# A change to a kernel

A Trainium2 kernel in raw Bass. Each change is traced through the code before it is run; then its result is given, and at the end why.

## The inputs

The reference program's inputs, by name, type and shape:

~~~text
x: float32 [6250, 256]
src: int32 [200000]
dst: int32 [200000]
edge_weight: float32 [200000]
L0_gnn_W1: float32 [256, 256]
L0_gnn_W2: float32 [256, 256]
L0_mix_wq: float32 [256, 256]
L0_mix_wk: float32 [256, 256]
L0_mix_wv: float32 [256, 256]
L0_mix_wo: float32 [256, 256]
L0_mix_bo: float32 [256]
L0_mix_ln_k_g: float32 [64]
L0_mix_ln_k_b: float32 [64]
L0_mix_ln_v_g: float32 [64]
L0_mix_ln_v_b: float32 [64]
L0_ffn_gate_w: float32 [256, 16]
L0_ffn_gate_b: float32 [16]
L0_ffn_w1: float32 [16, 256, 512]
L0_ffn_b1: float32 [16, 512]
L0_ffn_w2: float32 [16, 512, 256]
L0_ffn_b2: float32 [16, 256]
L0_ffn_gamma: float32 [256]
L0_ffn_beta: float32 [256]
~~~

## The kernel

This version passes the check below. Parts that the changes do not touch are left out, as marked.

~~~python
from contextlib import ExitStack
import concourse.bass as bass
from concourse import mybir
F32 = mybir.dt.float32
I32 = mybir.dt.int32
ALU = mybir.AluOpType
ACT = mybir.ActivationFunctionType
AX = mybir.AxisListType
P = 128
N = 6250
D = 256
E = 200000
T = -(-N // P)
# ... lines 14 to 24 left out
CT = 7
NC = T // CT
assert NC * CT == T and T % 2 == 1 and ST % 2 == 1
QT = 4
QK = 6
Q = P // QT
UG = QT * QK
GU = 32
HK = 3
HB = 3
# ... lines 35 to 42 stand in the diff
DC = NU * KB
NCH = C0 + DC + 6
EP = NCH * P
CG = 1
DG = NCH // 2
# ... lines 48 to 54 stand in the diff
FR = NCH // FG
FSTEPS = 2 * (FR * T + 1)
MMP = 99
MMC = NCH // MMP
assert EP >= E and 2 * DG == NCH and MMP * MMC == NCH and FR * FG == NCH
# ... lines 60 to 66 stand in the diff
    def link(self, ins):
        ins.then_inc(self.sem, 1)
        self.n += 1
        self.eng.wait_ge(self.sem, self.at + self.n)
    def post(self, ins):
        ins.then_inc(self.sem, 1)
        self.n += 1
    def until(self, back):
        self.eng.wait_ge(self.sem, self.at + (self.n - back))
    def turn(self, i, per):
        self.at = self.base + i * per
        self.n = 0
    def enter(self):
        self.base = self.at + self.n
    def leave(self, turns, per):
        assert self.n == per, self.n
        self.at, self.n = self.base + turns * per, 0
# ... lines 84 to 98 left out
def wait_from(eng, sem, value):
    if not isinstance(value, int) or value > 0:
        eng.wait_ge(sem, value)
def cols(a, start, n):
    return a[:, start:start + n] if isinstance(start, int) else a[:, bass.ds(start, n)]
def gps_layer(nc, x, src_t, dst_t, dst_g, wt_t, w1t, gw2, wq, wkv_t, wo_t, bo, kv_g, kv_b,
              gate_w, gate_b, w1, b1_t, w2, b2, gamma, beta, out):
    with ExitStack() as ctx:
        def sb(name, shape, dt=F32):
            return ctx.enter_context(nc.sbuf_tensor(name, shape, dt))
        def sem(name):
            return ctx.enter_context(nc.semaphore(name))
        def dram(name, shape, dt=F32):
            return nc.dram_tensor(name, shape, dt, kind="Internal").ap()
        sums = ctx.enter_context(nc.psum_tensor("sums", [P, 1024], F32))
        bank = [sums[:, 0:512], sums[:, 512:1024]]
        bank += [ctx.enter_context(nc.psum_tensor(f"bank{n}", [P, 512], F32))[:] for n in range(2, 8)]
        bld, app, plg, pld = [bank[2], bank[3], bank[5]], bank[4], bank[6], bank[7]
# ... lines 117 to 122 stand in the diff
        eo_d = dram("eo_d", [2 * NP, D])
        t0s = sb("t0s", [P, T * D])
# ... lines 125 to 134 stand in the diff
        fcol = sb("fcol", [1, FR + 1], I32)
        flo = sb("flo", [1, 2], I32)
        t0_i = sb("t0_i", [P, GU + NU], I32)
        drow = sb("drow", [P, 2, GU + NU])
        hots = sb("hots", [P, HB * HK * P])
        hot = [hots[:, k * P:(k + 1) * P] for k in range(FG)]
        hoth = [hots[:, b * HK * P:(b + 1) * HK * P].rearrange("p (k j q) -> p k j q", k=HK, q=Q) for b in range(HB)]
# ... lines 142 to 144 left out
        fsrc = sb("fsrc", [P, FG], I32)
        fdst = sb("fdst", [P, FG], I32)
        fwt = sb("fwt", [P, FG])
        drelf = sb("drelf", [P, FG])
# ... lines 149 to 151 left out
        iota_n = sb("iota_n", [P, P])
# ... lines 153 to 165 left out
        dk0 = sb("dk0", [P, GU + NU])
        reg = sb("reg", [P, 6])
        slab = pa[:, 0:T * P]
        slab3 = slab.rearrange("p (s q) -> p s q", q=P)
        gath = [pa[:, T * P + k * D:T * P + (k + 1) * D] for k in range(SLOTS)]
# ... lines 171 to 179 stand in the diff
        dsti = t1s[:, 0:NCH].bitcast(I32)
        srcd = t1s[:, NCH:NCH + DC].bitcast(I32)
        g0 = T * P
        ext = pa[:, g0:g0 + 2 * NCH].bitcast(I32).rearrange("p (c m) -> p c m", m=2)
        bp = pa[:, g0 + 3200:g0 + 3200 + DC]
        src_i = pa[:, g0 + 4040:g0 + 4040 + DC].bitcast(I32)
        exc = build[:, 0:DC]
        dtmp = build[:, 850:850 + NU]
# ... lines 188 to 191 left out
        gmn = pa[0:1, g0 + 3200:g0 + 3200 + 2 * FR].bitcast(I32).rearrange("o (m g) -> o m g", m=2)
        cnt = build[0:1, 1250:1251 + FR]
        one_row = build[0:1, 1650:1651 + FR]
        cum = build[0:1, 2050:2051 + FR]
        wkv = build[:, 0:1024].rearrange("p (a n) -> p a n", a=2)
        kvg, kvb = build[:, 1024:1536], build[:, 1536:2048]
# ... lines 198 to 213 stand in the diff
        xnr = [pa[:, 1024 + b * D:1024 + (b + 1) * D] for b in range(XR)]
        xT4 = [pa[:, 2048 + b * 512:2560 + b * 512] for b in range(2)]
        x1s = [pa[:, 3072 + b * D:3072 + (b + 1) * D] for b in range(XR)]
        yT = [pa[:, 4096 + b * D:4096 + (b + 1) * D].rearrange("p (a q) -> p a q", a=2) for b in range(2)]
        yk = pa[:, 7240:7240 + YR * RW].rearrange("p (q w) -> p q w", w=RW)
        y3 = t1s[:, 0:T * RW].rearrange("p (q w) -> p q w", w=RW)
# ... lines 220 to 233 left out
        iota_x = iota_n[:, 0:X]
# ... lines 235 to 238 left out
        pidx = [sb(f"pidx{b}", [P, CT, 2], I32) for b in range(2)]
# ... lines 240 to 251 left out
        eplc = [sb(f"eplc{b}", [P, 1], I32) for b in range(2)]
# ... lines 253 to 257 left out
        nt_i = build[:, 3260:3276].bitcast(I32)
# ... lines 259 to 262 left out
        eid = build[0:1, 3360:3360 + ST].bitcast(I32)
        erow = build[0:1, 3480:3480 + ST].bitcast(I32)
        eraw = build[0:1, 3600:3600 + 2 * ST].rearrange("o (m s) -> o m s", m=2)
        ends = build[0:1, 3840:3856].bitcast(I32)
        pairs = build[0:1, 3856:3857].bitcast(I32)
        s_wt = sem("s_wt"); s_wl = sem("s_wl"); s_pool = sem("s_pool"); s_pc = sem("s_pc"); s_dve = sem("s_dve")
        s_x = [sem(f"s_x{c}") for c in range(NC)]; s_xv = sem("s_xv"); s_xs = sem("s_xs"); s_xr = sem("s_xr")
        s_xn = sem("s_xn"); s_xst = sem("s_xst"); s_dst = sem("s_dst")
        s_sch = sem("s_sch"); s_sch_st = sem("s_sch_st"); s_sch_ld = sem("s_sch_ld"); s_tab = sem("s_tab")
# ... lines 272 to 277 stand in the diff
        s_he = sem("s_he"); s_hm = sem("s_hm"); s_hu = sem("s_hu"); s_acc = sem("s_acc"); s_h1 = sem("s_h1"); s_acc2 = sem("s_acc2")
        s_fi = sem("s_fi"); s_fg = sem("s_fg"); s_fd = sem("s_fd"); s_fo = sem("s_fo"); s_fm = sem("s_fm"); s_fe = sem("s_fe")
        s_m_ld = [sem(f"s_m_ld{b}") for b in range(2)]; s_m_tp = sem("s_m_tp"); s_m_xT = sem("s_m_xT")
        s_m_mm = sem("s_m_mm"); s_m_sq = sem("s_m_sq"); s_m_var = sem("s_m_var"); s_m_sd = sem("s_m_sd")
        s_m_r = sem("s_m_r"); s_m_kvn = sem("s_m_kvn"); s_m_acc = sem("s_m_acc"); s_wkv = sem("s_wkv")
        s_d_in = [sem(f"s_d_in{b}") for b in range(XR)]
        s_d_tp = sem("s_d_tp"); s_d_oT = sem("s_d_oT"); s_d_mm = sem("s_d_mm"); s_d_x1 = sem("s_d_x1")
        s_d_var = sem("s_d_var"); s_d_sd = sem("s_d_sd"); s_d_rs = sem("s_d_rs"); s_d_y = sem("s_d_y")
        s_kept = sem("s_kept"); s_d_yt = sem("s_d_yt"); s_d_yT = sem("s_d_yT"); s_d_lg = sem("s_d_lg")
        s_r_mask = sem("s_r_mask"); s_r_mm = sem("s_r_mm"); s_r_turn = sem("s_r_turn"); s_sc = [sem(f"s_sc{b}") for b in range(YR)]
        s_r_all = sem("s_r_all"); s_ends = sem("s_ends"); s_zs = sem("s_zs"); s_exp = sem("s_exp"); s_blank = sem("s_blank")
        s_e_w1 = [sem(f"s_e_w1{b}") for b in range(2)]; s_e_w2 = [sem(f"s_e_w2{b}") for b in range(2)]
        s_e_x = [sem(f"s_e_x{b}") for b in range(2)]
        s_e_tp = sem("s_e_tp"); s_e_yT = sem("s_e_yT"); s_eid = sem("s_eid"); s_pd = sem("s_pd")
        s_e_h = sem("s_e_h"); s_e_hT = sem("s_e_hT"); s_e_o = sem("s_e_o"); s_e_ev = sem("s_e_ev")
        s_e_st = [sem(f"s_e_st{b}") for b in range(2)]
        s_f_ld = [sem(f"s_f_ld{b}") for b in range(FS)]; s_f_xb = sem("s_f_xb"); s_f_ln = sem("s_f_ln")
        s_f_var = sem("s_f_var"); s_f_r = sem("s_f_r"); s_f_sd = sem("s_f_sd")
        s_f_out = sem("s_f_out"); s_f_st = [sem(f"s_f_st{b}") for b in range(FS)]
# ... lines 297 to 299 left out
        def first_row(eng):
            return (eng.value_load(flo[0:1, 0:1], min_val=0, max_val=FR),
                    eng.value_load(flo[0:1, 1:2], min_val=1, max_val=FR + 1))
        def row_of(first, j):
            return nc.s_assert_within(first + j, 0, FR, skip_runtime_bounds_check_because="the rows end with the last")
        def row_steps(eng, r):
            return (eng.value_load(cols(fst, r, 1), min_val=0, max_val=FSTEPS),
                    eng.value_load(cols(fst, r + 1, 1), min_val=1, max_val=FSTEPS))
        def total(eng):
            return eng.value_load(fst[0:1, FR + 1:FR + 2], min_val=1, max_val=FSTEPS)
        def window_of(eng, q):
            return eng.value_load(t0_i[0:1, q:q + 1], min_val=0, max_val=T - 2)
        SLOT1 = (("m", 4), ("m", 11), ("m", 18), ("m", 25), ("p", 0), ("p", 2), ("p", 4), ("p", 5))
        SLOT2 = (("p", 0), ("p", 1), ("p", 2), ("p", 3), ("p", 4), ("p", 5), ("p", 6), ("p", 3))
        def steps_at(i, where, n, layer):
# ... lines 315 to 327 stand in the diff
                (wo_s, wo_t.rearrange("(a p) n -> p a n", p=P)), (bo_s, bo.partition_broadcast(P)),
                (bet, beta.partition_broadcast(P)), (gam, gamma.partition_broadcast(P)),
                (gw, gate_w.rearrange("(a p) n -> p a n", p=P)), (gb, gate_b.partition_broadcast(P))]
        def tails(eng, half):
            for e in range(half, X, 2):
                end = eng.value_load(ends[0:1, e:e + 1], min_val=e * REG, max_val=e * REG + NP)
                eng.dma_start(ys_d[bass.ds(end, P), :], blank).then_inc(s_zs, 16)
        def half_of(eng):
            return eng.value_load(pairs[0:1, 0:1], min_val=NP // P - 1, max_val=ST // 2 - 1) + 1
        def expert(eng, i):
            return eng.value_load(cols(eid, i, 1), min_val=0, max_val=X)
# ... lines 339 to 344 left out
        def w1_load(eng, e, b):
            def load(e):
                eng.dma_start(we1[b], w1[bass.ds(e, 1), :, :].rearrange("o (a p) f -> p (o a) f", p=P)
                              ).then_inc(s_e_w1[b], 16)
                eng.dma_start(be1[b], b1_t[bass.ds(e, 1), :, :].rearrange("o p a -> p (o a)")
                              ).then_inc(s_e_w1[b], 16)
            new_expert(eng, e, s_e_w1[b], load)
        def w2_load(eng, e, b):
            def load(e):
                eng.dma_start(we2[b], w2[bass.ds(e, 1), :, :].rearrange("o (a p) f -> p (o a) f", p=P)
                              ).then_inc(s_e_w2[b], 16)
                eng.dma_start(be2[b], b2[bass.ds(e, 1), :].rearrange("o d -> (o d)").partition_broadcast(P)
# ... lines 357 to 360 left out
        def _(sp):
# ... lines 362 to 369 left out
            sp.dma_start(sched_d.rearrange("(p c) m -> p c m", c=MMC), mnmx[:]).then_inc(s_sch_st, 16)
            sp.wait_ge(s_sch_st, 16)
            sp.dma_start(ext, sched_d.rearrange("c m -> (c m)").partition_broadcast(P)
                         .rearrange("p (c m) -> p c m", m=2)).then_inc(s_sch_ld, 16)
# ... lines 374 to 381 stand in the diff
            for c in range(NC):
                sp.dma_start(block_rows(h1_d, c), block_sb(t1s, c)).then_inc(s_h1, 16)
            for to, given in late:
                sp.dma_start(to, given).then_inc(s_wl, 16)
# ... lines 386 to 390 left out
            for p in range(CT):
                sp.wait_ge(s_slab[p], 16 * NU)
                sp.wait_ge(s_ap, CT * NU)
                slab_load(0, p)
            for i in range(NU):
                for p in range(CT):
                    sp.wait_ge(s_ap, i * CT + CT * NU + p + 1)
                    if i < NU - 1:
# ... lines 399 to 428 left out
            def slot_row(i):
                return sp.value_load(cols(erow, i, 1), min_val=0, max_val=X * REG + (X - 2) * P)
            def y_load(row, b):
                sp.dma_start(ys[b], ys_d[bass.ds(row, P), :]).then_inc(s_e_x[b], 16)
# ... lines 433 to 455 left out
        def _(pool):
            pool.iota(iota_n[:], [[1, P]], base=0, channel_multiplier=0,
# ... lines 458 to 462 left out
            pool.iota(iotaw.rearrange("p (s w) -> p s w", w=W), [[1, T], [T, W]], base=0, channel_multiplier=0,
                      allow_small_or_imprecise_dtypes=True).then_inc(s_pool, 1)
            pool.iota(fcol[:], [[FG, FR + 1]], base=0, channel_multiplier=0).then_inc(s_pool, 1)
# ... lines 466 to 468 left out
            pool.memset(zero[:], 0.0).then_inc(s_pool, 1)
            pool.wait_ge(s_pc, 2)
            pool.affine_select(out=ident[:], in_=ident[:], compare_op=ALU.not_equal, fill=1.0, base=0,
                               pattern=[[-1, P]], channel_multiplier=1).then_inc(s_pool, 1)
# ... lines 473 to 481 stand in the diff
                if g >= RING:
                    pool.wait_ge(s_hu, g - RING + 1)
                for j in range(QT):
                    n = s // QK * UG + j * QK + s % QK
                    pool.indirect_dma_start(gath[g % RING * QT + j], None, table, bass.IndirectOffsetOnAxis(
                        ap=srcs[:, n:n + 1], axis=0)).then_inc(s_g[g % RING], 16)
            def all_rows(layer, table):
# ... lines 489 to 491 left out
                with pool.Fori(0, n_rows) as j:
# ... lines 493 to 496 left out
                    at = pool.value_load(cols(fcol, r, 1), min_val=0, max_val=NCH - FG)
                    for to, given in ((fsrc, src_t), (fdst, dst_t), (fwt, wt_t)):
                        pool.dma_start(to[:], cols(given, at, FG)).then_inc(s_fi, 16)
                    pool.wait_ge(s_fi, (n_rows + j + 1 if layer else j + 1) * 48)
                    pool.nop(nofuse=True)
                    for k in range(FG):
                        pool.indirect_dma_start(gath[k], None, table,
                                                bass.IndirectOffsetOnAxis(ap=fsrc[:, k:k + 1], axis=0)
                                                ).then_inc(s_fg, 16)
                pool.wait_ge(s_fg, (n_rows + n_rows if layer else n_rows) * (16 * FG))
# ... lines 507 to 514 left out
            def keep(u):
                pool.wait_ge(s_d_x1, u + 1)
                pool.tensor_tensor(t0s[:, u * D:(u + 1) * D], x1s[u % XR], bet, ALU.add).then_inc(s_kept, 1)
            def scatter(u):
                pool.wait_ge(s_r_turn, u // CT + 1)
                pool.wait_ge(s_d_y, u + 1)
                for k, row in enumerate((y3[:, u, :], yk[:, u % YR, :])):
                    pool.indirect_dma_start(ys_d, bass.IndirectOffsetOnAxis(
# ... lines 523 to 533 left out
            def e_scatter(i, b, n, last):
                pool.wait_ge(s_e_ev, i + 1)
                pool.nop(nofuse=True)
                pool.indirect_dma_start(eo_d, bass.IndirectOffsetOnAxis(ap=eplc[b][:], axis=0), eo[b], None,
# ... lines 538 to 540 left out
            def c_tile(i, b, n):
                pool.wait_ge(s_f_ln, i + 1)
                pool.tensor_tensor(cy[b][2], cy[b][1], gam, ALU.mult).then_inc(s_f_xb, 1)
# ... lines 544 to 549 left out
        def _(act):
            for to, given in early:
                act.dma_start(to, given).then_inc(s_wt, 16)
            def norm_block(c):
                act.wait_ge(s_xr, c + 1)
                for t in range(c * CT, (c + 1) * CT):
                    a = t0s[:, t * D:(t + 1) * D]
                    ins = act.activation(a, a, ACT.Identity, bias=nba[:, t:t + 1], scale=rsa[:, t:t + 1])
                ins.then_inc(s_xn, 1)
            act.wait_ge(s_wt, 16 * len(early))
            act.activation(dstf[:], dsti[:, 0:C0], ACT.Copy).then_inc(s_dst, 1)
            for c in range(NC):
                act.wait_ge(s_xv, c + 1)
                a = sda[:, c * CT:(c + 1) * CT]
                act.activation(a, a, ACT.Sqrt).then_inc(s_xs, 1)
# ... lines 565 to 574 stand in the diff
                act.wait_ge(s_ap, i * CT + p + 1)
                act.wait_ge(s_slab[p], i * 16 + 16)
                act.activation(plane(p), zero[:].broadcast_to([P, CT * P]), ACT.Copy).then_inc(s_z, 1)
            def takes(steps, layer):
                for s in steps:
                    if s % QK == QK - 1:
                        u = s // QK
# ... lines 582 to 586 left out
            def take_dense(i, layer):
                d = NU * layer + i
                act.wait_ge(s_ap, d * CT + CT)
                wait_from(act, s_pld, d)
                act.nop(nofuse=True)
# ... lines 592 to 606 stand in the diff
            def turned(u):
                act.wait_ge(s_m_tp, u + 1)
                act.nop(nofuse=True)
                act.activation(xT, kvt[:, 0:D].rearrange("p (a q) -> p a q", a=2), ACT.Copy).then_inc(s_m_xT, 1)
# ... lines 611 to 614 left out
            def roots(u):
                act.wait_ge(s_m_var, u + 1)
                act.activation(r8[:, 1, :], r8[:, 0, :], ACT.Sqrt).then_inc(s_m_sd, 1)
            act.wait_ge(s_acc, 1)
            for i in range(NU):
                u, kv = i * KV, kv_of(i)
                for p in range(CT):
# ... lines 622 to 631 left out
                    takes(steps_at(i, "p", p, 1), 1)
# ... lines 633 to 642 left out
            def norm_y(u):
# ... lines 644 to 647 left out
                for to in (y3[:, u, 0:D], yk[:, u % YR, 0:D]):
                    ins = act.activation(to, x1s[u % XR], ACT.Identity, bias=f[:, 3:4], scale=f[:, 2:3])
# ... lines 650 to 670 left out
            def e_tile(i, b, n, last):
# ... lines 672 to 675 left out
                for f in range(4):
                    ins = act.activation(hT[b][:, f, :], bank[2 + b][:, f * P:(f + 1) * P], ACT.Relu,
                                         bias=be1[b][:, f:f + 1])
# ... lines 679 to 701 left out
            def f_norm(i, b):
                act.wait_ge(s_f_r, i + 1)
                act.activation(cy[b][1], cy[b][0], ACT.Identity, bias=crs[b][:, 3:4], scale=crs[b][:, 2:3]
# ... lines 705 to 713 left out
        def _(pe):
# ... lines 715 to 719 left out
            pe.wait_ge(s_wt, 16 * len(early))
# ... lines 721 to 726 left out
            pe.wait_ge(s_tab, 1)
            def build_chunk(c):
                pe.wait_ge(s_lo, c + 1)
                pe.wait_ge(s_mv, c + 1)
                pe.wait_ge(s_bev, c + 1)
                pe.matmul(bld[c % BLD][:, 0:WT], lohot[c % LR], mvs[c % MR], start=True, stop=True
                          ).then_inc(s_bmm, 1)
            def apply(i, p, table, layer):
                d = NU * layer + i
                if p == 0 and d > 0:
                    pe.wait_ge(s_obd, d)
                if layer == 0:
                    pe.wait_ge(s_bev, i * KB + KB + BLD)
                else:
                    pe.wait_ge(s_slab[p], i * 16 + 16 * NU + 16)
                for s in range(p * CT, (p + 1) * CT):
                    ins = pe.matmul(app[:, 0:D], slab3[:, s, :], table[:, s * D:(s + 1) * D], start=s == 0,
                                    stop=s == T - 1)
                ins.then_inc(s_ap, 1)
            def gathered(s, layer):
                u, k = s // QK, s % QK
# ... lines 748 to 750 left out
                if k % HK == 0:
                    pe.wait_ge(s_hm, g // HK + 1)
                pe.wait_ge(s_g[g % RING], 16 * QT * (g // RING + 1))
                for j in range(QT):
                    ins = pe.matmul(bank[u % 2][j * Q:(j + 1) * Q, 0:D], hoth[g // HK % HB][:, k % HK, j, :],
# ... lines 756 to 773 left out
            def all_gathered(steps, layer):
                for s in steps:
                    gathered(s, layer)
                    if s % QK == 1 and s > QK:
                        place_gathered(s // QK - 1, layer)
            def all_rows(layer):
                first, n_rows = first_row(pe)
                steps = total(pe)
                with pe.Fori(0, n_rows) as j:
                    r = row_of(first, j)
                    before, after = row_steps(pe, r)
                    pe.wait_ge(s_fg, (n_rows + j + 1 if layer else j + 1) * (16 * FG))
# ... lines 786 to 858 left out
            place_dense(NU - 1, 1)
# ... lines 860 to 885 left out
            def gate_mm(u):
# ... lines 887 to 890 left out
                for a in range(2):
                    ins = pe.matmul(bank[5 + u // CT % 2][:, q * X:(q + 1) * X], yT[u % 2][:, a, :], gw[:, a, :],
# ... lines 893 to 948 left out
        def _(dve):
# ... lines 950 to 955 left out
            mark(s_bmm, CREDIT)
            mark(s_bev, BLD)
            mark(s_fe)
            dve.wait_ge(s_sch_ld, 16)
            link(dve.tensor_reduce(mnmx[:, :, 0], dgr, AX.X, ALU.min))
            dve.tensor_reduce(mnmx[:, :, 1], dgr, AX.X, ALU.max).then_inc(s_sch, 1)
            def scales(c):
# ... lines 963 to 965 left out
                dve.scalar_tensor_tensor(out=nba[:, a], in0=mva[:, a, 0], scalar=-1.0, in1=rsa[:, a],
                                         op0=ALU.mult, op1=ALU.mult).then_inc(s_xr, 1)
# ... lines 968 to 984 left out
            def by_unit(a):
                return a.rearrange("p (k c) -> p k c", c=KB)
            def by_run(a):
                return a.rearrange("p (k c) -> p k c", c=QK)
            def by_row(a):
                return a.rearrange("p (u j) -> p u j", j=QT)
            lows, highs = by_unit(ext[:, C0:C0 + DC, 0]), by_unit(ext[:, C0:C0 + DC, 1])
            dkd = dk0[:, GU:GU + NU]
            def per_unit(a):
                return a.unsqueeze(2).broadcast_to([P, NU, KB])
            link(dve.tensor_reduce(dkg[:], by_run(ext[:, 0:C0, 0]), AX.X, ALU.min))
            link(dve.tensor_reduce(gmx, by_run(ext[:, 0:C0, 1]), AX.X, ALU.max))
            link(dve.tensor_reduce(dk0[:, 0:GU], by_row(dkg[:]), AX.X, ALU.min))
            link(dve.tensor_reduce(umx, by_row(gmx), AX.X, ALU.max))
            link(dve.tensor_reduce(dkd, lows, AX.X, ALU.min))
            link(dve.tensor_tensor(gwd, gmx, dkg[:], ALU.subtract))
            link(dve.tensor_tensor(umx, umx, dk0[:, 0:GU], ALU.subtract))
            link(dve.tensor_reduce(reg[:, 0:1], gwd, AX.X, ALU.max))
            link(dve.tensor_reduce(reg[:, 2:3], umx, AX.X, ALU.max))
            link(dve.tensor_scalar(dkd, dkd, float(NP - P), None, ALU.min))
            link(dve.tensor_scalar(dtmp, dkd, float(P - W), None, ALU.add))
            link(dve.tensor_tensor(by_unit(bp), lows, per_unit(dtmp), ALU.min))
# ... lines 1007 to 1013 stand in the diff
            link(dve.tensor_tensor(reg[:, 1:2], reg[:, 1:2], reg[:, 2:3], ALU.mult))
            link(dve.tensor_scalar(reg[:, 2:3], reg[:, 1:2], -1.0, None, ALU.mult))
            link(dve.tensor_scalar(reg[:, 3:4], reg[:, 1:2], -1.0, 1.0, ALU.mult, ALU.add))
            link(dve.tensor_scalar(reg[:, 4:5], reg[:, 3:4], FAR, None, ALU.mult))
            link(dve.tensor_scalar(dkr[:], dkg[:], reg[:, 4:5], None, ALU.add))
            link(dve.tensor_tensor(exc, dsti[:, C0:C0 + DC], bp, ALU.subtract))
            link(dve.tensor_scalar(src_i, srcd, 7, None, ALU.arith_shift_right))
            link(dve.scalar_tensor_tensor(out=exc, in0=exc, scalar=float(T), in1=src_i, op0=ALU.mult, op1=ALU.add))
            link(dve.tensor_scalar(exc, exc, 1.0, reg[:, 2:3], ALU.add, ALU.mult))
# ... lines 1023 to 1028 stand in the diff
            for j in range(QT):
                a = slice(j * Q, (j + 1) * Q)
                link(dve.tensor_scalar(run_row[a, :], tok[a, 0:1], -float(j * Q), None, ALU.add))
                link(dve.scalar_tensor_tensor(out=drow[a, 1, 0:GU], in0=t0_i[a, 0:GU], scalar=-float(P),
                                              in1=by_row(dkg[a, :])[:, :, j], op0=ALU.mult, op1=ALU.add))
                link(dve.tensor_scalar(drow[a, 0, 0:GU], drow[a, 1, 0:GU], run_row[a, :], None, ALU.add))
            link(dve.scalar_tensor_tensor(out=drow[:, 1, GU:GU + NU], in0=t0_i[:, GU:GU + NU], scalar=-float(P), in1=dkd,
                                          op0=ALU.mult, op1=ALU.add))
            link(dve.tensor_scalar(drow[:, 0, GU:GU + NU], drow[:, 1, GU:GU + NU], tok[:, 0:1], None, ALU.add))
            link(dve.tensor_scalar(drow[:, 1, :], drow[:, 0, :], -float(P), None, ALU.add))
            ext_rows = ext[0:1, :, :].rearrange("o (g c) m -> o g c m", c=FG)
            link(dve.tensor_reduce(gmn[:, 0, :], ext_rows[:, :, :, 0], AX.X, ALU.min))
            link(dve.tensor_reduce(gmn[:, 1, :], ext_rows[:, :, :, 1], AX.X, ALU.max))
            link(dve.tensor_scalar(gmn, gmn, 7, None, ALU.arith_shift_right))
            link(dve.memset(cnt, 0.0))
            link(dve.tensor_tensor(cnt[:, 0:FR], gmn[:, 1, :], gmn[:, 0, :], ALU.subtract))
            link(dve.tensor_scalar(cnt, cnt, 1.0, None, ALU.add))
            link(dve.tensor_scalar(cnt[:, 0:FR], cnt[:, 0:FR], reg[0:1, 3:4], None, ALU.mult))
            link(dve.memset(one_row, 1.0))
            link(dve.tensor_tensor_scan(cum, one_row, cnt, 0.0, ALU.mult, ALU.add))
            link(dve.tensor_scalar(fcol[:], fcol[:], float(NCH - FG), None, ALU.min))
# ... lines 1050 to 1052 left out
            link(dve.tensor_copy(ftm[:, 0:FR], gmn[:, 0, :]))
            link(dve.tensor_scalar(flo[:, 0:1], reg[0:1, 1:2], float(FR), None, ALU.mult))
            link(dve.tensor_scalar(flo[:, 1:2], reg[0:1, 3:4], float(FR), 1.0, ALU.mult, ALU.add))
            dve.wait_ge(s_w, 1)
            for i in range(2):
# ... lines 1058 to 1078 stand in the diff
                if g >= HB:
                    dve.wait_ge(s_hu, HK * (g - HB) + HK)
                u, half = g // 2 % GU, g % 2
                n = u * UG
                if half == 0:
                    wait_from(dve, s_hm, g - 2)
                    dve.tensor_tensor(by_run(drel[u % 2][:]), by_run(dstf[:, n:n + UG]),
                                      dkr[:, u * QT:(u + 1) * QT].unsqueeze(2).broadcast_to([P, QT, QK]), ALU.subtract
                                      ).then_inc(s_dr, 1)
                    dve.wait_ge(s_dr, g // 2 + 1)
                def over_hots(a):
                    return by_run(a).rearrange("p j k -> p k j")[:, half * HK:(half + 1) * HK, :].unsqueeze(3
                           ).broadcast_to([P, HK, QT, Q])
                row = iota_n[:, 0:Q].unsqueeze(1).unsqueeze(1).broadcast_to([P, HK, QT, Q])
                to = hoth[g % HB]
                dve.tensor_tensor(to, row, over_hots(drel[u % 2][:]), ALU.is_equal).then_inc(s_he, 1)
                dve.wait_ge(s_he, g + 1)
                dve.tensor_tensor(to, to, over_hots(wts[:, n:n + UG]), ALU.mult).then_inc(s_hm, 1)
            def place_hots(k, q, n, s_pl, s_hp):
                wait_from(dve, s_pl, n)
                for h in range(2):
                    dve.tensor_scalar(hotp[k][h][:], iota_n[:], drow[:, h, q:q + 1], None, ALU.is_equal).then_inc(s_hp, 1)
            added = [0, 0]
            def place_add(k, q, table):
# ... lines 1103 to 1107 left out
                a = table[:, bass.ds(t * D, 2 * D)]
# ... lines 1109 to 1112 left out
            def dense_hots(i, layer):
                place_hots(1, GU + i, NU * layer + i, s_pld, s_hpd)
            def all_gathered(steps, layer, table):
                for s in steps:
                    if (s + AHEAD) % HK == 0 and s + AHEAD < STEPS:
                        half_hots((STEPS * layer + s + AHEAD) // HK)
                    if s % QK == 3:
                        gathered_hots(s // QK, layer)
                    if s % QK == 2 and s > QK:
                        place_add(0, s // QK - 1, table)
            def all_rows(layer, table):
# ... lines 1124 to 1127 left out
                dve.wait_ge(s_pad, (layer + 1) * NU)
                with dve.Fori(0, n_rows) as j:
                    r = row_of(first, j)
                    dve.wait_ge(s_fi, (n_rows + j + 1 if layer else j + 1) * 48)
                    before, after = row_steps(dve, r)
                    low = dve.value_load(cols(ftm, r, 1), min_val=0, max_val=T - 1)
                    with dve.Fori(before, after) as step:
# ... lines 1135 to 1137 left out
                        dve.tensor_scalar(drelf[:], fdst[:], tcol0[:, bass.ds(t, 1)], None,
                                          ALU.subtract).then_inc(s_fd, 1)
                        dve.wait_ge(s_fd, n + 1)
                        for k in range(FG):
                            ins = dve.tensor_scalar(hot[k], iota_n[:], drelf[:, k:k + 1], fwt[:, k:k + 1],
                                                    ALU.is_equal, ALU.mult)
                        ins.then_inc(s_fo, 1)
                        dve.wait_ge(s_fm, n + 1)
                        a = table[:, bass.ds(t * D, D)]
                        dve.scalar_tensor_tensor(out=a, in0=bank[0][:, 0:D], scalar=reg[:, 3:4], in1=a,
# ... lines 1148 to 1169 stand in the diff
            mark(s_acc)
            for k in range(2):
                half_hots(STEPS // HK + k)
            dve.wait_ge(s_ap, CT * NU)
# ... lines 1174 to 1176 left out
            link(dve.tensor_reduce(hsum, wv, AX.X, ALU.add))
            link(dve.tensor_scalar(hsum, hsum, 1.0 / HD, None, ALU.mult))
            dve.tensor_tensor(wv, wv, hsum.unsqueeze(2).broadcast_to([P, 2 * H2, HD]), ALU.subtract
                              ).then_inc(s_wkv, 1)
            def kv_vars(u):
                dve.wait_ge(s_m_sq, u + 1)
                dve.tensor_reduce(r8[:, 0, :], sq.rearrange("p (h c) -> p h c", c=HD), AX.X, ALU.add
                                  ).then_inc(s_m_r, 1)
                dve.wait_ge(s_m_r, u * 5 + 1)
                dve.tensor_scalar(r8[:, 0, :], r8[:, 0, :], 1.0 / HD, EPS, ALU.mult, ALU.add).then_inc(s_m_var, 1)
            def kv_norm(u):
                dve.wait_ge(s_m_sd, u + 1)
                dve.reciprocal(r8[:, 1, :], r8[:, 1, :]).then_inc(s_m_r, 1)
# ... lines 1190 to 1192 left out
                dve.tensor_tensor(kvn.rearrange("p (h c) -> p h c", c=HD),
                                  kvm.rearrange("p (h c) -> p h c", c=HD),
                                  r8[:, 1, :].unsqueeze(2).broadcast_to([P, H2, HD]), ALU.mult).then_inc(s_m_r, 1)
                dve.wait_ge(s_m_r, u * 5 + 3)
                dve.tensor_tensor(kvn, kvn, kvg, ALU.mult).then_inc(s_m_r, 2)
                dve.wait_ge(s_m_r, u * 5 + 5)
                dve.tensor_tensor(kvn, kvn, kvb, ALU.add).then_inc(s_m_kvn, 1)
            def mix_in():
                dve.wait_ge(s_m_acc, T)
                link(dve.memset(kvT, 0.0))
                for h in range(4):
                    p, o = h // 2, (h % 2) * HD
                    link(dve.tensor_scalar(kvT[o:o + HD, p, o:o + HD], kvs[o:o + HD, p * P + o:p * P + o + HD],
                                           1.0 / N, None, ALU.mult))
# ... lines 1207 to 1215 left out
            for i in range(NU):
                u, kv = i * KV, kv_of(i)
                for p in range(CT):
                    all_gathered(steps_at(i, "p", p, 1), 1, t0s)
# ... lines 1220 to 1236 left out
            place_add(1, GU + NU - 1, t0s)
            all_rows(1, t0s)
            dve.wait_ge(s_ap, 2 * CT * NU)
# ... lines 1240 to 1244 left out
            dve.memset(blank[:, D:RW], float(NONE)).then_inc(s_blank, 1)
            link(dve.tensor_scalar(eoff, iota_x, float(REG), None, ALU.mult))
            link(dve.memset(mrow, 0.0))
            def x1_rows(u):
# ... lines 1249 to 1255 left out
                dve.tensor_tensor(x1s[b], x1s[b], bo_s, ALU.add).then_inc(s_d_x1, 1)
# ... lines 1257 to 1260 left out
            def scale_y(u):
# ... lines 1262 to 1264 left out
                dve.scalar_tensor_tensor(out=f[:, 3:4], in0=fmv[u % XR][:, 0:1], scalar=-1.0, in1=f[:, 2:3],
                                         op0=ALU.mult, op1=ALU.mult).then_inc(s_d_rs, 1)
# ... lines 1267 to 1270 left out
            def choose(c):
# ... lines 1272 to 1275 left out
                link(dve.tensor_tensor(lgs[:, 0], lgb, over_tiles(gb), ALU.add))
                for k in range(2):
                    link(dve.tensor_reduce(tmx[:, :, k], lgs[:, k], AX.X, ALU.max))
                    link(dve.tensor_tensor(ne, lgs[:, k], over_experts(tmx[:, :, k]), ALU.not_equal))
                    link(dve.scalar_tensor_tensor(out=ne, in0=ne, scalar=float(X), in1=over_tiles(iota_x),
                                                  op0=ALU.mult, op1=ALU.add))
                    link(dve.tensor_reduce(tix, ne, AX.X, ALU.min))
                    link(dve.tensor_tensor(ohx[:, k], over_tiles(iota_x), over_experts(tix), ALU.is_equal))
                    if k == 0:
                        link(dve.scalar_tensor_tensor(out=lgs[:, 1], in0=ohx[:, 0], scalar=-3.0e38, in1=lgs[:, 0],
                                                      op0=ALU.mult, op1=ALU.add))
# ... lines 1287 to 1291 left out
            def places_of(c):
# ... lines 1293 to 1295 left out
                dve.tensor_scalar(yk[:, c % 2 * CT:(c % 2 + 1) * CT, D], tok[:, c * CT:(c + 1) * CT], float(NP), None,
# ... lines 1297 to 1300 left out
                for k in range(2):
                    link(dve.tensor_tensor(prod[:, k], ohx[:, k], rank, ALU.mult))
                    link(dve.tensor_reduce(posf[:, :, k], prod[:, k], AX.X, ALU.add))
# ... lines 1304 to 1317 left out
            link(dve.tensor_scalar(nt_i, totals, float(P - 1), None, ALU.add))
# ... lines 1319 to 1341 left out
            dve.tensor_tensor(pw[1][:], mxa[:, :, 1], mxa[:, :, 0], ALU.subtract).then_inc(s_pd, 1)
# ... lines 1343 to 1354 left out
            def c_tile(i, b, n):
# ... lines 1356 to 1370 left out
                if second:
                    own.until(1 if first else 0)
                    dve.scalar_tensor_tensor(out=crs[p][:, 3:4], in0=cmv[p][:, 0:1], scalar=-1.0,
                                             in1=crs[p][:, 2:3], op0=ALU.mult, op1=ALU.mult).then_inc(s_f_r, 1)
# ... lines 1375 to 1433 left out
~~~

## The check

Each version is built for the chip and then run in the instruction-level simulator with its race detector on. The run must end, and the outputs must be finite and agree with the reference within bounds. A version can fail by a data race, a semaphore race, a deadlock, NaN or inf, wrong values, a read of memory that it has not written, or a refusal by the build. The simulator fills memory that was never written with NaN and refuses most reads of bytes that still belong to an earlier tile.

## Change 1, to the kernel above

~~~diff
--- before.py
+++ after.py
@@ -35,8 +35,11 @@
 STEPS = GU * QK
 NU = 27
 KB = 30
-LR = 10
-MR = 10
+LR = 12
+MR = 18
+EARLY_LO = 12
+EARLY_MV = 15
+TABS = 2
 W = 7
 WT = W * T
 C0 = GU * UG
@@ -48,7 +51,7 @@
 RING = 5
 SLOTS = RING * QT
 BLD = 3
-CREDIT = 12
+CREDIT = 20
 AHEAD = 4
 FAR = 1.0e6
 FG = 4
@@ -60,7 +63,7 @@
 KV = 2
 KVT = (T - 1) // KV
 assert KV * KVT + 1 == T and KVT + 2 < NU
-assert KB % LR == 0 and KB % 5 == 0 and QK % HK == 0 and FG * P <= HB * HK * P
+assert KB % 2 == 0 and EARLY_LO <= LR and EARLY_MV <= MR and QK % HK == 0 and FG * P <= HB * HK * P
 class Links:
     def __init__(self, eng, sem):
         self.eng, self.sem, self.at, self.n = eng, sem, 0, 0
@@ -117,6 +120,8 @@
         kvt, kvm, kvs = bank[2], bank[3], bank[5]
         xn_d = dram("xn_d", [NP, D])
         h1_d = dram("h1_d", [NP, D])
+        tab_d = dram("tab_d", [P, 2 * DC])
+        off_d = dram("off_d", [1, DC], I32)
         slab_d = dram("slab_d", [NU * P, T * P])
         sched_d = dram("sched_d", [NCH, 2], I32)
         ys_d = dram("ys_d", [X * REG + (X - 1) * P, RW])
@@ -125,10 +130,11 @@
         t1s = sb("t1s", [P, T * RW])
         pa = sb("pa", [P, T * P + SLOTS * D])
         build = sb("build", [P, LR * P + MR * WT + WT])
-        l1tab = sb("l1tab", [P, 3 * DC])
+        tabs = [sb(f"tabs{b}", [P, 3, KB]) for b in range(TABS)]
+        offs = [sb(f"offs{b}", [1, KB], I32) for b in range(TABS)]
         srcs = sb("srcs", [P, C0], I32)
         dstf = sb("dstf", [P, C0])
-        wts = sb("wts", [P, NCH])
+        wts = sb("wts", [P, C0])
         mnmx = sb("mnmx", [MMP, MMC, 2], I32)
         fst = sb("fst", [1, FR + 2], I32)
         ftm = sb("ftm", [1, FR + 1], I32)
@@ -171,9 +177,10 @@
         lohot = [build[:, k * P:(k + 1) * P] for k in range(LR)]
         mvs = [build[:, LR * P + k * WT:LR * P + (k + 1) * WT] for k in range(MR)]
         iotaw = build[:, LR * P + MR * WT:]
-        lo = l1tab[:, 0:DC]
-        nkey = l1tab[:, DC:2 * DC]
-        off = l1tab[:, 2 * DC:3 * DC].bitcast(I32)
+        SCRATCH = NCH + 4 * DC
+        tab = t1s[:, NCH + DC:NCH + 3 * DC]
+        lo, nkey = tab[:, 0:DC], tab[:, DC:2 * DC]
+        off = t1s[:, NCH + 3 * DC:SCRATCH].bitcast(I32)
         dgr = build[0:MMP, 0:MMC * P].bitcast(I32).rearrange("p (c e) -> p c e", e=P)
         w1t_s = build[:, 2560:3072].rearrange("p (a n) -> p a n", a=2)
         gw2_s = build[:, 3072:3584].rearrange("p (a n) -> p a n", a=2)
@@ -198,16 +205,17 @@
         sq, kvn = build[:, 2048:2560], build[:, 2560:3072]
         xno = [build[:, 3072 + b * D:3072 + (b + 1) * D] for b in range(2)]
         xT = build[:, 3584:3840].rearrange("p (a q) -> p a q", a=2)
-        r8 = l1tab[:, 1840:1856].rearrange("p (m h) -> p m h", m=2)
-        hsum = l1tab[:, 1856:1872]
+        after = build[:, 4024:5896]
+        r8 = after[:, 1840:1856].rearrange("p (m h) -> p m h", m=2)
+        hsum = after[:, 1856:1872]
         t1 = sq.rearrange("p (a n) -> p a n", a=2)
         kvT = kvn[:, 0:D].rearrange("p (a n) -> p a n", a=2)
         mixm = build[:, 0:512].rearrange("p (a n) -> p a n", a=2)
-        wq_s = l1tab[:, 0:512].rearrange("p (a n) -> p a n", a=2)
-        wo_s = l1tab[:, 512:1024].rearrange("p (a n) -> p a n", a=2)
-        bo_s, bet, gam = (l1tab[:, 1024 + k * D:1024 + (k + 1) * D] for k in range(3))
-        gw = l1tab[:, 1792:1824].rearrange("p (a n) -> p a n", a=2)
-        gb = l1tab[:, 1824:1840]
+        wq_s = after[:, 0:512].rearrange("p (a n) -> p a n", a=2)
+        wo_s = after[:, 512:1024].rearrange("p (a n) -> p a n", a=2)
+        bo_s, bet, gam = (after[:, 1024 + k * D:1024 + (k + 1) * D] for k in range(3))
+        gw = after[:, 1792:1824].rearrange("p (a n) -> p a n", a=2)
+        gb = after[:, 1824:1840]
         XR = 4
         YR = 2 * CT
         xin = [pa[:, b * D:(b + 1) * D] for b in range(XR)]
@@ -272,6 +280,7 @@
         s_w = sem("s_w"); s_wc = sem("s_wc")
         s_lo = sem("s_lo"); s_mv = sem("s_mv"); s_mt = sem("s_mt"); s_bmm = sem("s_bmm"); s_bev = sem("s_bev")
         s_z = sem("s_z"); s_ap = sem("s_ap"); s_t1z = sem("s_t1z")
+        s_tst = sem("s_tst"); s_tl = sem("s_tl")
         s_obg = sem("s_obg"); s_hpg = sem("s_hpg"); s_plg = sem("s_plg"); s_pag = sem("s_pag")
         s_obd = sem("s_obd"); s_hpd = sem("s_hpd"); s_pld = sem("s_pld"); s_pad = sem("s_pad"); s_slab = [sem(f"s_slab{p}") for p in range(CT)]
         s_g = [sem(f"s_g{b}") for b in range(RING)]; s_dr = sem("s_dr")
@@ -315,13 +324,16 @@
             first, after = STEPS * i // NU, STEPS * (i + 1) // NU
             slots = sorted((SLOT2 if layer else SLOT1)[:after - first])
             return [first + k for k, slot in enumerate(slots) if slot == (where, n)]
+        def chunk_at(m):
+            return m // 2 + m % 2 * (KB // 2)
         def kv_of(i):
             return KV if i < KVT else 1 if i == KVT else 0
         def rows(t, i):
             return t[i * P:(i + 1) * P, :] if isinstance(i, int) else t[bass.ds(i * P, P), :]
         def plane(p):
             return slab[:, p * CT * P:(p + 1) * CT * P]
-        early = [(srcs[:], src_t[:, 0:C0]), (srcd, src_t[:, C0:C0 + DC]), (dsti, dst_t[:, 0:NCH]), (wts[:], wt_t[:, 0:NCH]),
+        early = [(srcs[:], src_t[:, 0:C0]), (srcd, src_t[:, C0:C0 + DC]), (dsti, dst_t[:, 0:NCH]), (wts[:], wt_t[:, 0:C0]),
+                 (tabs[0][:, 2, :], wt_t[:, C0:C0 + KB]), (tabs[1][:, 2, :], wt_t[:, C0 + KB:C0 + 2 * KB]),
                  (w1t_s, w1t.rearrange("(a p) n -> p a n", p=P)), (gw2_s, gw2.rearrange("(a p) n -> p a n", p=P))]
         late = [(wkv, wkv_t.rearrange("(a p) n -> p a n", p=P)), (kvg, kv_g.partition_broadcast(P)),
                 (kvb, kv_b.partition_broadcast(P)), (wq_s, wq.rearrange("(a p) n -> p a n", p=P)),
@@ -374,8 +386,22 @@
             for c in range(NC):
                 sp.wait_ge(s_xn, c + 1)
                 sp.dma_start(block_rows(xn_d, c), block_sb(t0s, c)).then_inc(s_xst, 16)
+            sp.wait_ge(s_tab, 1)
+            sp.dma_start(tab_d, tab).then_inc(s_tst, 16)
+            sp.dma_start(off_d, off[0:1, :]).then_inc(s_tst, 16)
+            sp.wait_ge(s_tst, 32)
+            def turn_tables(i):
+                b = i % TABS
+                sp.wait_ge(s_lo, (i - TABS) * KB + KB)
+                sp.wait_ge(s_mv, (i - TABS) * KB + KB)
+                c = i * KB
+                sp.dma_start(tabs[b][:, 0:2, :], tab_d.rearrange("p (k c) -> p k c", k=2)[:, :, c:c + KB]).then_inc(s_tl, 16)
+                sp.dma_start(tabs[b][:, 2, :], wt_t[:, C0 + c:C0 + c + KB]).then_inc(s_tl, 16)
+                sp.dma_start(offs[b][:], off_d[:, c:c + KB]).then_inc(s_tl, 16)
             for i in range(NU):
                 sp.wait_ge(s_bev, i * KB + KB + BLD)
+                if i + TABS < NU:
+                    turn_tables(i + TABS)
                 for p in range(CT):
                     sp.dma_start(rows(slab_d, i)[:, p * CT * P:(p + 1) * CT * P], plane(p)).then_inc(s_slab[p], 16)
             sp.wait_ge(s_acc, 1)
@@ -473,9 +499,10 @@
             pool.affine_select(out=tri[:], in_=tri[:], compare_op=ALU.is_ge, fill=1.0, base=0,
                                pattern=[[-1, P]], channel_multiplier=1).then_inc(s_pool, 1)
             pool.memset(slab, 0.0).then_inc(s_z, CT)
-            pool.memset(t1s[:, NCH + DC:T * D], 0.0).then_inc(s_t1z, 1)
+            pool.memset(t1s[:, SCRATCH:T * D], 0.0).then_inc(s_t1z, 1)
             pool.wait_ge(s_tab, 1)
-            pool.memset(t1s[:, 0:NCH + DC], 0.0).then_inc(s_t1z, 1)
+            pool.wait_ge(s_tst, 32)
+            pool.memset(t1s[:, 0:SCRATCH], 0.0).then_inc(s_t1z, 1)
             pool.wait_ge(s_xst, 16 * NC)
             def gathers(s, layer, table):
                 g = STEPS * layer + s
@@ -565,10 +592,14 @@
                 if c > 0:
                     norm_block(c - 1)
             norm_block(NC - 1)
-            def moving(c):
+            def moving(i, m):
+                c = i * KB + m
                 a = mvs[c % MR]
+                if m == 0 and i >= TABS:
+                    act.wait_ge(s_tl, 48 * (i - TABS + 1))
                 act.wait_ge(s_bmm, c - MR + 1 + CREDIT)
-                act.activation(a, iotaw, ACT.Abs, bias=nkey[:, c:c + 1]).then_inc(s_mt, 1)
+                k = chunk_at(m)
+                act.activation(a, iotaw, ACT.Abs, bias=tabs[i % TABS][:, 1, k:k + 1]).then_inc(s_mt, 1)
                 act.wait_ge(s_mt, c + 1)
                 act.activation(a, a, ACT.Relu, bias=ones[:, 0:1], scale=-1.0).then_inc(s_mv, 1)
             def blanks(i, p):
@@ -592,15 +623,17 @@
                 act.activation(ob[1][:], app[:, 0:D], ACT.Copy).then_inc(s_obd, 1)
             act.wait_ge(s_pool, 9)
             act.wait_ge(s_tab, 1)
-            for c in range(MR):
-                moving(c)
+            for m in range(EARLY_MV):
+                moving(0, m)
             for i in range(NU):
                 for m in range(KB):
-                    if i * KB + m + MR < DC:
-                        moving(i * KB + m + MR)
+                    if m + EARLY_MV < KB:
+                        moving(i, m + EARLY_MV)
                     takes(steps_at(i, "m", m, 0), 0)
                 for p in range(CT):
                     if i < NU - 1:
+                        for m in range(p * 3, min(EARLY_MV, (p + 1) * 3)):
+                            moving(i + 1, m)
                         blanks(i, p)
                     takes(steps_at(i, "p", p, 0), 0)
                 take_dense(i, 0)
@@ -1007,7 +1040,13 @@
             link(dve.tensor_tensor(by_unit(off), by_unit(bp), per_unit(dkd), ALU.subtract))
             link(dve.tensor_tensor(by_unit(exc), highs, by_unit(bp), ALU.subtract))
             link(dve.tensor_reduce(reg[:, 1:2], exc, AX.X, ALU.max))
+            apart = exc.rearrange("p (k c) -> p k c", c=KB)[:, 0:NU - 1, 0:KB // 2 + 1]
+            off3 = off.rearrange("p (k c) -> p k c", c=KB)[:, 0:NU - 1, :]
+            link(dve.tensor_tensor(apart, off3[:, :, KB // 2 - 1:KB], off3[:, :, 0:KB // 2 + 1], ALU.subtract))
+            link(dve.tensor_reduce(reg[:, 4:5], apart, AX.XY, ALU.min))
+            link(dve.tensor_scalar(reg[:, 4:5], reg[:, 4:5], float(W), None, ALU.is_ge))
             link(dve.tensor_scalar(reg[:, 0:1], reg[:, 0:1], float(Q - 1), None, ALU.is_le))
+            link(dve.tensor_tensor(reg[:, 0:1], reg[:, 0:1], reg[:, 4:5], ALU.mult))
             link(dve.tensor_scalar(reg[:, 1:2], reg[:, 1:2], float(W - 1), None, ALU.is_le))
             link(dve.tensor_scalar(reg[:, 2:3], reg[:, 2:3], float(P - 1), None, ALU.is_le))
             link(dve.tensor_tensor(reg[:, 1:2], reg[:, 0:1], reg[:, 1:2], ALU.mult))
@@ -1023,6 +1062,9 @@
             link(dve.tensor_scalar(nkey, exc, 1.0, None, ALU.add))
             link(dve.tensor_scalar(src_i, srcd, P - 1, None, ALU.bitwise_and))
             link(dve.tensor_copy(lo, src_i))
+            for b in range(TABS):
+                link(dve.tensor_copy(tabs[b][:, 0:2, :], tab.rearrange("p (k c) -> p k c", k=2)[:, :, b * KB:(b + 1) * KB]))
+                link(dve.tensor_copy(offs[b][:], off[0:1, b * KB:(b + 1) * KB]))
             link(dve.tensor_copy(t0_i[:], dk0[:]))
             link(dve.tensor_scalar(t0_i[:], t0_i[:], 7, None, ALU.arith_shift_right))
             link(dve.tensor_scalar(t0_i[:], t0_i[:], float(T - 2), None, ALU.min))
@@ -1058,21 +1100,24 @@
                 link(dve.tensor_copy(w12[:, i, :], bank[6 + i][:, 0:D]))
             mark(s_tab)
             dve.wait_ge(s_tab, 1)
-            def lo_hot(c):
-                if c < DC:
-                    dve.wait_ge(s_bmm, c - LR + 1 + CREDIT)
-                    dve.tensor_scalar(lohot[c % LR], iota_n[:], lo[:, c:c + 1], wts[:, C0 + c:C0 + c + 1],
-                                      ALU.is_equal, ALU.mult).then_inc(s_lo, 1)
-            def offsets(c):
+            def lo_hot(i, m):
+                c, k, a = i * KB + m, chunk_at(m), tabs[i % TABS]
+                if m == 0 and i >= TABS:
+                    dve.wait_ge(s_tl, 48 * (i - TABS + 1))
+                dve.wait_ge(s_bmm, c - LR + 1 + CREDIT)
+                dve.tensor_scalar(lohot[c % LR], iota_n[:], a[:, 0, k:k + 1], a[:, 2, k:k + 1], ALU.is_equal, ALU.mult
+                                  ).then_inc(s_lo, 1)
+            def offsets(i):
                 return nc.values_load_multi_w_load_instructions(
-                    off[0:1, c:c + KB], engines=[mybir.EngineType.DVE], min_val=0, max_val=P - W,
+                    offs[i % TABS][0:1, :], engines=[mybir.EngineType.DVE], min_val=0, max_val=P - W,
                     skip_runtime_bounds_check_because="it is bounded by the subtraction from the span's end")[1]
-            def add_chunk(c, at):
-                if c % KB == 0:
-                    dve.wait_ge(s_z, c // KB * CT + CT)
+            def add_chunk(i, m, at):
+                c = i * KB + m
+                if m == 0:
+                    dve.wait_ge(s_z, i * CT + CT)
                 dve.wait_ge(s_bmm, c + 1 + CREDIT)
-                dve.wait_ge(s_bev, c + BLD)
-                part = slab3[:, :, bass.ds(at, W)]
+                dve.wait_ge(s_bev, c + BLD - (0 if i == NU - 1 else 1))
+                part = slab3[:, :, bass.ds(at[chunk_at(m)], W)]
                 dve.tensor_tensor(part, bld[c % BLD][:, 0:WT].rearrange("p (s w) -> p s w", w=W), part, ALU.add
                                   ).then_inc(s_bev, 1)
             def half_hots(g):
@@ -1148,22 +1193,28 @@
                                                  op0=ALU.mult, op1=ALU.add).then_inc(s_fe, 1)
             half_hots(0)
             half_hots(1)
-            for c in range(LR):
-                lo_hot(c)
+            for m in range(EARLY_LO):
+                lo_hot(0, m)
             dve.wait_ge(s_t1z, 2)
+            at = offsets(0)
             for i in range(NU):
-                at = offsets(i * KB)
                 for m in range(KB):
-                    c = i * KB + m
-                    add_chunk(c, at[m])
-                    lo_hot(c + LR)
-                    if m == 6 and i > 0:
+                    add_chunk(i, m, at)
+                    if m + EARLY_LO < KB:
+                        lo_hot(i, m + EARLY_LO)
+                    all_gathered(steps_at(i, "m", m, 0), 0, t1s)
+                if i < NU - 1:
+                    at = None
+                    at = offsets(i + 1)
+                for p in range(CT):
+                    if p == 0 and i > 0:
                         place_add(1, GU + i - 1, t1s)
-                    if m == 20:
+                    all_gathered(steps_at(i, "p", p, 0), 0, t1s)
+                    if i < NU - 1:
+                        for m in range(p * 2, min(EARLY_LO, (p + 1) * 2)):
+                            lo_hot(i + 1, m)
+                    if p == 3:
                         dense_hots(i, 0)
-                    all_gathered(steps_at(i, "m", m, 0), 0, t1s)
-                for p in range(CT):
-                    all_gathered(steps_at(i, "p", p, 0), 0, t1s)
             place_add(0, GU - 1, t1s)
             place_add(1, GU + NU - 1, t1s)
             all_rows(0, t1s)
~~~

### Trace

1. Hunks, in order.
   - Constants: LR 10→12, MR 10→18, EARLY_LO 12, EARLY_MV 15, TABS 2, CREDIT 12→20, and a new assert.
   - DRAM: `tab_d` and `off_d` are new.
   - SBUF: `l1tab` goes, `tabs[2]` and `offs[2]` come, `wts` shrinks to C0 columns, `build` grows through LR and MR.
   - Views: `lo`, `nkey` and `off` move into `t1s`; `r8`, `hsum`, `wq_s`, `wo_s`, `bo_s`, `bet`, `gam`, `gw`, `gb` move to `after = build[:, 4024:5896]`.
   - Semaphores `s_tst`, `s_tl`.
   - `chunk_at`, and two more loads in `early`.
   - SP: stores of the tables, and `turn_tables`.
   - Pool: the memset of `t1s` is split at SCRATCH.
   - ACT: `moving(i, m)`.
   - DVE setup: the `apart` test on `reg`, and copies to `tabs` and `offs`.
   - DVE loop: `lo_hot`, `offsets`, `add_chunk` with a looser `s_bev` wait, and a new unit loop.

2. Space. C0 = 768, DC = 810, NCH = 1584. `build` goes from 5053 to 8053 columns, +12000 bytes. `l1tab` gives back 9720 and `wts` 816*4 = 3264. `tabs` add 720 and `offs` 240. The net is −24 bytes a partition, so there is no new pressure.

3. Do the moved views collide? In `t1s`: `dsti` 0:1584, `srcd` 1584:2394, `tab` 2394:4014, `off` 4014:4824 = SCRATCH. The early memset starts at SCRATCH, and the other waits on `s_tab` and `pool.wait_ge(s_tst, 32)`, so both stores have read their source. In `build`: hots 0:1536, `mvs` 1536:7710, `iotaw` 7710:8053. Printed scratch there ends at 3584 during setup. `after` is filled by `late` loads behind `sp.wait_ge(s_acc, 1)`, when all chunks are consumed. Later printed users end at 3857. Some views are left out and cannot be judged.

4. `early` has its own length in `act.wait_ge(s_wt, 16 * len(early))`. The DVE wait before `dsti` is left out; one semaphore carries these loads. The weight column `tabs[b][:, 2, :]` and the DVE copies into `tabs[b][:, 0:2, :]` are disjoint bytes.

5. `apart`: is every consecutive pair covered? `chunk_at` gives 0, 15, 1, 16, ..., 14, 29, a permutation of 30. The order k+15 then k+1 needs off[k+15]−off[k+1], a distance of 14, which the slices 14:30 minus 0:16 hold. The order k then k+15 is wider if offsets ascend. Shapes are [P, 26, 16] on all three sides. `reg[:, 4:5]` is consumed before `reg[:, 4:5]` takes FAR. The last unit is excluded here, and keeps the full wait through `(0 if i == NU - 1 else 1)`.

6. Does the looser wait break across a unit edge? At c = 30 the wait is `s_bev` ≥ 32, one add short. But `dve.wait_ge(s_z, i * CT + CT)` at 14 needs ACT's `blanks(0, p)`, which waits `s_ap`, and PE's `apply` waits `s_bev` ≥ 33. The last add is done. PSUM reuse: PE waits `s_bev` ≥ c+1 with 3 in credit, so chunk c−3 has been read.

7. Rings and credit. `moving` at c = 0 waits 0−18+1+20 = 3, met by the mark of 20. `moving(1, 14)`, c = 44, waits 47, so 27 matmuls, chunk 26 done, the former owner of slot 44%18 = 26%18. `lo_hot(1, 11)`, c = 41, waits 50, so 30 matmuls, and chunk 29 is its former owner. ACT's p loop covers m 0..14 in five planes, DVE's 0..11 in six. These close.

8. Table turn, write side. For unit 2 SP runs `turn_tables(2)` in its trip 0: it waits `s_bev` 33, `s_lo` 30, `s_mv` 30, then writes `tabs[0]` and `sp.dma_start(offs[b][:], off_d[:, c:c + KB]).then_inc(s_tl, 16)`. Unit 0's reads are over: the register loads of `offs[0]` precede its adds. No overwrite too early, and no cycle, since SP waits only on finished work of unit 0.

9. Table turn, read side. Who reads `offs[0]` for unit 2, and after which wait? In DVE trip i = 1, right after the m loop, `at = offsets(i + 1)` loads 30 registers from `offs[0]`. The DVE waits for `s_tl` only in `lo_hot`: `if m == 0 and i >= TABS: dve.wait_ge(s_tl, 48 * (i - TABS + 1))`. `lo_hot(2, 0)` is called later, in the p loop at p = 0. At i = 0 `offsets(1)` reads `offs[1]`, filled by the DVE's own linked copy, so the first uncovered read is `offsets(2)`.

10. Is there another path that orders it? ACT waits `s_tl` ≥ 48 in `moving(2, 0)`, at its own trip 1, plane 0. The DVE's last add before the load, chunk 59, needs only `s_mv` 60, which is `moving(1, 29)`. So that ACT wait is not behind the DVE. `s_z` 14 leads through ACT to `s_slab[p]` ≥ 16, set by slab DMAs issued on SP after the three table DMAs. That leads to the table DMAs only through their place ahead of the slab DMAs on one queue. The Trainium skill (DMA: Bandwidth & Descriptors) says completion is not FIFO per issuing engine, and that a reader of what a DMA wrote should wait for that DMA's completion semaphore. It also says a semaphore write is strongly ordered behind earlier writes of the same SDMA engine, so slab transfers on 16 engines could protect this on silicon. A semaphore-based race detector need not grant it. The same gap repeats for units 3 to 26.

11. `s_tl` itself: can turn 3 feed the wait meant for turn 2? Turn 3 is issued in SP trip 1 after `s_bev` 63, `s_lo` 60, `s_mv` 60, none of which needs `s_tl` ≥ 48. So six DMAs can share `s_tl` while DVE's `lo_hot(2, 0)` or ACT's `moving(2, 0)` waits for 48. This is a second weakness, resting on the same queue order through the slabs. It is met after the load of step 9: `s_bev` 63 comes from the add just before that load, and the table DMAs of turn 3 follow it.

12. The remaining new accesses hold: `tab_d` is read after `s_tst` 32, DVE touches `t1s` after `s_t1z` 2.

13. Forecast. The first fault met is the DVE load from `offs[0]` against the SP DMA that writes it, with no wait on `s_tl` in between. In time the DMA will usually have landed, so values would likely be right, but nothing explicit orders the two. The shared `s_tl` comes second. A pass would need the detector to count queue order through `s_slab`. A data race is expected.

Verdict before the run: it fails with a data race (chance of passing: 27 in 100).

### Result

The version failed with a semaphore race.

~~~text
SemaphoreRace: SP (I-98) increments semaphore 133:s_tl from 48 to 64 and is not ordered after Activation (I-8007)'s wait for it >= 48, which can be met by SP (I-87) (incremented it to 48) and also by this update: on hardware the wait may pass after either.
~~~

## Trying a fix

Step 11: on 133:s_tl, turn 2 raises the count to 48 at I-87, and turn 3's first DMA, I-98, reaches 64 unordered against Activation's I-8007 wait. One semaphore per buffer is needed; the DVE wait is moved before step 9's `offsets` load.

~~~diff
--- before.py
+++ after.py
@@ -281,5 +281,5 @@
         s_lo = sem("s_lo"); s_mv = sem("s_mv"); s_mt = sem("s_mt"); s_bmm = sem("s_bmm"); s_bev = sem("s_bev")
         s_z = sem("s_z"); s_ap = sem("s_ap"); s_t1z = sem("s_t1z")
-        s_tst = sem("s_tst"); s_tl = sem("s_tl")
+        s_tst = sem("s_tst"); s_tl = [sem(f"s_tl{b}") for b in range(TABS)]
         s_obg = sem("s_obg"); s_hpg = sem("s_hpg"); s_plg = sem("s_plg"); s_pag = sem("s_pag")
         s_obd = sem("s_obd"); s_hpd = sem("s_hpd"); s_pld = sem("s_pld"); s_pad = sem("s_pad"); s_slab = [sem(f"s_slab{p}") for p in range(CT)]
@@ -396,7 +396,7 @@
                 sp.wait_ge(s_mv, (i - TABS) * KB + KB)
                 c = i * KB
-                sp.dma_start(tabs[b][:, 0:2, :], tab_d.rearrange("p (k c) -> p k c", k=2)[:, :, c:c + KB]).then_inc(s_tl, 16)
-                sp.dma_start(tabs[b][:, 2, :], wt_t[:, C0 + c:C0 + c + KB]).then_inc(s_tl, 16)
-                sp.dma_start(offs[b][:], off_d[:, c:c + KB]).then_inc(s_tl, 16)
+                sp.dma_start(tabs[b][:, 0:2, :], tab_d.rearrange("p (k c) -> p k c", k=2)[:, :, c:c + KB]).then_inc(s_tl[b], 16)
+                sp.dma_start(tabs[b][:, 2, :], wt_t[:, C0 + c:C0 + c + KB]).then_inc(s_tl[b], 16)
+                sp.dma_start(offs[b][:], off_d[:, c:c + KB]).then_inc(s_tl[b], 16)
             for i in range(NU):
                 sp.wait_ge(s_bev, i * KB + KB + BLD)
@@ -597,5 +597,5 @@
                 a = mvs[c % MR]
                 if m == 0 and i >= TABS:
-                    act.wait_ge(s_tl, 48 * (i - TABS + 1))
+                    act.wait_ge(s_tl[i % TABS], 48 * (i // TABS))
                 act.wait_ge(s_bmm, c - MR + 1 + CREDIT)
                 k = chunk_at(m)
@@ -1103,10 +1103,10 @@
             def lo_hot(i, m):
                 c, k, a = i * KB + m, chunk_at(m), tabs[i % TABS]
-                if m == 0 and i >= TABS:
-                    dve.wait_ge(s_tl, 48 * (i - TABS + 1))
                 dve.wait_ge(s_bmm, c - LR + 1 + CREDIT)
                 dve.tensor_scalar(lohot[c % LR], iota_n[:], a[:, 0, k:k + 1], a[:, 2, k:k + 1], ALU.is_equal, ALU.mult
                                   ).then_inc(s_lo, 1)
             def offsets(i):
+                if i >= TABS:
+                    dve.wait_ge(s_tl[i % TABS], 48 * (i // TABS))
                 return nc.values_load_multi_w_load_instructions(
                     offs[i % TABS][0:1, :], engines=[mybir.EngineType.DVE], min_val=0, max_val=P - W,
~~~

Turn 4 is the next to raise buffer 0's semaphore; its `s_lo` and `s_mv` waits for 90 follow both readers' waits for 48. The DVE wait now precedes the offset loads and, in program order, `lo_hot`. Turn i+1 needs only work of unit i-1, so the earlier wait closes no cycle. One more semaphore is used. The remaining risk is a fault in left-out views or the looser `s_bev` wait that the first message hid. Chance of passing: 75 in 100.

The patched version passed the check.

The run confirms the whole patch under the check, not on a chip; it tried no hunk alone, so it does not show whether the load of `offs` needed its moved wait. The patch cures the fault. The DVE now waits for the next turn's tables before plane 0's `place_add` and `all_gathered`. "One semaphore per buffer is needed" is too strong: holding turn 3 until turn 2's DMAs had completed would also order the increments.

## Why change 1 failed

The rule for a `wait_ge` on DMA increments is that an increment which the wait did not count must be ordered after that wait, or after the increments that it counted. Turn 3 has neither: `s_bev` 63, `s_lo` 60 and `s_mv` 60 do not need `moving(2, 0)`, and the only printed path from turn 2's completions leads through later slab DMAs, which by the message does not order the increment to 48. Before the change `l1tab` held every unit's tables, so there was no refill to count.

On a chip the DMA page warns that two DMAs sharing a semaphore can release a wait early. Here, however, unit 1's adds wait on `s_z`, behind slab DMAs issued on SP after turn 2's, and that page says a semaphore write lands after the earlier writes of its engine. Turn 2 had thus probably landed before turn 3 was issued. Harm is unclear; not run.

The trace in hindsight. Step 11 found this fault, values included, but closed with "It is met after the load of step 9", and step 13 ranked it second. That order is unsupported: turn 3 is ordered behind the add of chunk 59, not behind the load that follows it. Both gaps rested on the same path through `s_slab`, which step 10 left open with "need not grant it". The message settles it for the semaphore: under the check a slab's completion does not stand for turn 2's increment to 48. The forecast of "A data race" chose between the two gaps without a ground in the printed code.

The message does not show whether the load would also be refused; not run. The patched version lacks that gap, since `offsets` now waits on `s_tl[i % TABS]` before it reads.

To carry over. When buffers are refilled in turn by DMA under one cumulative semaphore, check that the next refill's issue conditions lie behind every consumer's wait for the previous refill, or behind the completion of that previous refill. If they do not, one semaphore per buffer works when a buffer's own reuse waits supply that order.
